# A change to a kernel

A Trainium2 kernel in raw Bass. Each change is traced through the code before it is run; then its result is given, and at the end why.

## The inputs

From the reference program:

~~~python
kernel_name = 'mk_perceiver_d1_seqx_r8_c9f770'
~~~

The reference program's inputs, by name, type and shape:

~~~text
x: float32 [4, 128, 128]
ctx_1024: float32 [4, 2048, 128]
L0_xattn_rel_pos_emb: float32 [32, 16]
L0_xattn_sa_norm_g: float32 [6, 128]
L0_xattn_sa_wq: float32 [6, 128, 1024]
L0_xattn_sa_wkv: float32 [6, 128, 128]
L0_xattn_sa_wo: float32 [6, 1024, 128]
L0_xattn_sa_out_g: float32 [6, 128]
L0_xattn_sa_null_kv: float32 [6, 2, 64]
L0_xattn_ca_norm_g: float32 [6, 128]
L0_xattn_ca_wq: float32 [6, 128, 1024]
L0_xattn_ca_wkv: float32 [6, 128, 128]
L0_xattn_ca_wo: float32 [6, 1024, 128]
L0_xattn_ca_out_g: float32 [6, 128]
L0_xattn_ca_null_kv: float32 [6, 2, 64]
L0_xattn_ff_norm_g: float32 [6, 128]
L0_xattn_ff_w1: float32 [6, 128, 1024]
L0_xattn_ff_w2: float32 [6, 512, 128]
L0_xattn_final_g: float32 [128]
L0_xattn_proj_w: float32 [128, 128]
L0_attn_ln_w: float32 [128]
L0_attn_ln_b: float32 [128]
L0_attn_wq: float32 [16, 128, 8]
L0_attn_wk: float32 [16, 128, 8]
L0_attn_wv: float32 [16, 128, 8]
L0_attn_wo: float32 [128, 128]
L0_ffn_wf: float32 [128, 128]
L0_ffn_uf: float32 [128, 128]
L0_ffn_bf: float32 [128]
L0_ffn_wi: float32 [128, 128]
L0_ffn_ui: float32 [128, 128]
L0_ffn_bi: float32 [128]
L0_ffn_wc: float32 [128, 128]
L0_ffn_uc: float32 [128, 128]
L0_ffn_bc: float32 [128]
L0_ffn_wo: float32 [128, 128]
L0_ffn_uo: float32 [128, 128]
L0_ffn_bo: float32 [128]
L0_ffn_in_c: float32 [128]
~~~

## The kernel

This version passes the check below. Parts that the changes do not touch are left out, as marked.

~~~python
from contextlib import ExitStack
import concourse.bass as bass
from concourse import mybir
ALU = mybir.AluOpType
# ... lines 5 to 10 stand in the diff
M = 2048
KT_N = M // 128
FF = 512
NBUCK = 32
EPS = 1e-5
GH = 4
NG = H // GH
QCOL = GH * N
UNIT = 1024.0
SIM_SCALE = 16.0 / (UNIT * UNIT)
RUNS = L * B
# ... lines 22 to 28 stand in the diff
C_FINAL, C_LNW, C_LNB, C_BF, C_BI, C_BC, C_INC = range(7)
class Links:
    def __init__(self, eng, sem, base):
        self.eng, self.sem, self.base, self.k = eng, sem, base, 0
    def __call__(self, ins):
        self.k += 1
        ins.then_inc(self.sem, 1)
        self.eng.wait_ge(self.sem, self.base + self.k)
def build(nc, x, ctxT, wpack, gcols, gout, null_k, null_v, tail_w, tail_cols, bo, emb,
          c_pack, out):
    with ExitStack() as ctx:
        def sb(name, shape, dt=F32):
            return ctx.enter_context(nc.sbuf_tensor(name, shape, dt))
# ... lines 42 to 44 left out
        def sem(name):
            if name not in sems:
                sems[name] = ctx.enter_context(nc.semaphore(name))
            return sems[name]
        def dram(name, shape):
            return nc.dram_tensor(name, shape, F32, kind="Internal").ap()
        psS = psum("psS", [128, SLOTS, 512])
        psO = psum("psO", [128, 2, 512])
        psA = psum("psA", [128, 512])
        psL = psum("psL", [128, 2, 512])
# ... lines 55 to 62 left out
        sinT = C[:, 544:576]
        hmask = C[:, 576:592]
        ident16 = sb("ident16", [128, 128], F16)
        emb_sb = sb("emb_sb", [NBUCK, H])
# ... lines 67 to 75 stand in the diff
        x_in = sb("x_in", [128, B, D])
        xs = sb("xs", [128, B, D])
        class Rows:
            def __init__(self, tag):
# ... lines 80 to 87 left out
        front = Rows("front")
        back = Rows("back")
# ... lines 90 to 100 left out
        QT = sb("QT", [128, 2, H * N], F16)
        KTs = sb("KTs", [128, 2, 128], F16)
        Vs = sb("Vs", [128, 128])
        ctx_sb = sb("ctx_sb", [128, M])
        kraw = sb("kraw", [128, KT_N, DH])
        ksq = sb("ksq", [128, KT_N, DH])
# ... lines 107 to 113 stand in the diff
        nks = sb("nks", [2 * L, 3, DH], F16)
        NKC = sb("NKC", [128, 2, 2 * L], F16)
        nkcs = sb("nkcs", [128, 2], F16)
        nkc = sb("nkc", [128, 2, 2], F16)
        rows_sb = sb("rows_sb", [33, H * N])
        E0 = rows_sb[0:1, :]
        NV = rows_sb[32:33, 0:2 * L * 128].rearrange("p (l d) -> p l d", d=128)
        nvs = sb("nvs", [1, 128])
# ... lines 122 to 143 stand in the diff
        block = ctx.enter_context(nc.Block())
        FRONT_LINKS, BACK_LINKS = 18, 11
# ... lines 146 to 176 stand in the diff
            def window(core, back, front):
                for s in range(STEPS_ALL):
                    if core is not None and core_step is not None:
                        core_step(s, *core)
                    for name in plan.get(s, ()):
                        part = {"b": back, "f": front, "e": core}[name[0]]
                        if part is not None:
                            stages[name](*part)
            window(None, None, (0, 0))
            window((0, 0), None, (1, 1))
            with eng.Fori(0, (RUNS - 2) // 2) as k:
                window((k * 2 + 1, 1), (k * 2, 0), (k * 2 + 2, 0))
                window((k * 2 + 2, 0), (k * 2 + 1, 1), (k * 2 + 3, 1))
            window((RUNS - 1, 1), (RUNS - 2, 0), None)
            window(None, (RUNS - 1, 1), None)
        @block.sync
        def _(sp):
            for dst, src in ((C[:], c_pack), (emb_sb[:], emb), (gcol[:], gcols), (nk[:], null_k),
# ... lines 195 to 202 stand in the diff
            sp.dma_start(bias0, ET[0:H, 384:512]).then_inc(sem("bias_out"), 16)
            sp.wait_ge(sem("bias_out"), 48)
            for i in range(2):
                sp.dma_start(toeplitz[i].rearrange("p (h n) -> p h n", n=N),
# ... lines 207 to 228 stand in the diff
            sp.wait_ge(sem("out"), 16 * B)
        @block.gpsimd
        def _(pool):
            nc.gpsimd.memset(neghalf[:], -0.5).then_inc(sem("pool_consts"), 1)
            nc.gpsimd.memset(Vs[:, DH:128], 1.0).then_inc(sem("pool_consts"), 1)
# ... lines 234 to 239 left out
                nc.gpsimd.tensor_tensor(out_, in_, neghalf[0:out_.shape[0], 0:width], ALU.pow).then_inc(sem(done), 1)
            power(rn[0:12, 0:1], ssc[0:12, 0:1], 1, "null_ss", 1, "null_rn")
            pool.wait_ge(sem("ET_exp"), 4)
# ... lines 243 to 249 stand in the diff
                return lambda n, par: power(rows.rstd[:], rows.ve[:], 1, tag + "_var", n + 1, tag + "_rstd")
            def head_power(tag, width):
                return lambda n, par: power(rn[:, 0:width], ssc[:, 0:width], width, tag + "_ss", n + 1, tag + "_rn")
            drive(pool, PLAN_POOL, {
                "f_sa": row_power(front, "sa"), "f_sa_q": head_power("sa", 17), "f_out": row_power(front, "sao"),
# ... lines 255 to 261 left out
        def _(dve):
            nc_v = nc.vector
            def layernorm(link, rows, tag, n, src, dst):
# ... lines 265 to 267 left out
                nc_v.tensor_scalar(rows.ve[:], rows.mv[:, 1:2], EPS, None, ALU.add).then_inc(sem(tag + "_var"), 1)
# ... lines 269 to 276 left out
            nc_v.tensor_scalar(ssc[0:12, 0:1], ss[0:12, 0:1], 1e-24, 1.0 / (UNIT * UNIT), ALU.max, ALU.mult).then_inc(sem("null_ss"), 1)
# ... lines 278 to 281 left out
            nc_v.tensor_tensor(nks[:, 1, :], nkn[:], nks[:, 0, :], ALU.subtract).then_inc(sem("null_split"), 1)
            dve.wait_ge(sem("null_T"), 1)
            nc_v.tensor_copy(NKC[:], psLh[0][:, 0:2, 0:2 * L]).then_inc(sem("NKC"), 1)
# ... lines 285 to 288 left out
            src, dst = 512, 640
            shift = 1
            while shift < N:
# ... lines 292 to 294 left out
                src, dst = dst, src
                shift *= 2
            nc_v.tensor_copy(ET[0:H, 256:384], ET[0:H, src:src + N]).then_inc(sem("bias_ready"), 1)
            nc_v.tensor_tensor(ET[0:H, 384:512], ET[0:H, 128:256], ET[0:H, src:src + N], ALU.subtract).then_inc(sem("bias_ready"), 1)
            for g in range(4):
                dve.wait_ge(sem("flip_mm"), g + 1)
                dve.wait_ge(sem("bias_in"), 64)
                nc_v.tensor_tensor(ET[:, g * 512:(g + 1) * 512], psFour[g],
                                   rowmax[:, g * 512:(g + 1) * 512], ALU.subtract).then_inc(sem("ET_sub"), 1)
            dve.wait_ge(sem("x_in"), 16)
            dve.wait_ge(sem("pool_consts"), POOL_CONSTS)
# ... lines 306 to 313 stand in the diff
            def norms(tag, heads):
                def stage(n, par):
                    dve.wait_ge(sem(tag + "_sq"), n + 1)
                    links["front"](nc_v.tensor_reduce(ss[:, 0:heads], qsq[:, 0:heads, :], AX_X, ALU.add))
                    nc_v.tensor_tensor(ssc[:, 0:heads], ss[:, 0:heads], tiny[:, 0:heads], ALU.max).then_inc(sem(tag + "_ss"), 1)
                return stage
            def split(tag, heads):
                def stage(n, par):
                    dve.wait_ge(sem(tag + "_rn"), n + 1)
                    nc_v.tensor_tensor(qn[:, 0:heads, :], qraw[:, 0:heads, :],
                                       rn[:, 0:heads].unsqueeze(2).broadcast_to([128, heads, DH]), ALU.mult).then_inc(sem(tag + "_qn"), 1)
# ... lines 325 to 334 stand in the diff
            def turned(rows, tag, k, src):
                def stage(n, par):
# ... lines 337 to 353 stand in the diff
                link(nc_v.tensor_scalar(front.x[:], xs[:, n % B, :], 1.0, None, ALU.mult))
                link(nc_v.tensor_scalar(nkcs[:], NKC[:, :, n // B], 1.0, None, ALU.mult))
                link(nc_v.tensor_scalar(nvs[:], NV[:, n // B, :], 1.0, None, ALU.mult))
                link(nc_v.tensor_scalar(nkc[:, par], NKC[:, :, n // B + L], 1.0, None, ALU.mult))
                nc_v.tensor_scalar(nv[:, par], NV[:, n // B + L, :], 1.0, None, ALU.mult).then_inc(sem("null_ready"), 1)
            def f_rot(n, par):
# ... lines 360 to 366 left out
                links["front"](nc_v.tensor_tensor(pb[:, :, :, 1], pairs[:, :, :, 0], sinb[:, :, :, 1], ALU.mult))
                nc_v.tensor_tensor(first, rota, rotb, ALU.add).then_inc(sem("sa_rot"), 1)
            def f_KT_sa(n, par):
                dve.wait_ge(sem("sa_kT"), n + 1)
                nc_v.tensor_copy(KTs[:], psLh[0][:, 0:2, :]).then_inc(sem("sa_KT"), 1)
            def weigh(g, null):
                def stage(n, par):
                    if null:
                        dve.wait_ge(sem("sa_nexp"), n * NG + g + 1)
                        nc_v.tensor_tensor(Psn[:, g % 2, :], Psn[:, g % 2, :], E0[:, g * QCOL:(g + 1) * QCOL], ALU.mult).then_inc(sem("sa_np"), 1)
                    else:
                        dve.wait_ge(sem("sa_exp"), n * NG + g + 1)
# ... lines 379 to 393 stand in the diff
                links["front"](nc_v.tensor_reduce(ss[:, 0:16], ksq[:], AX_X, ALU.add))
                nc_v.tensor_scalar(ssc[:, 0:16], ss[:, 0:16], 1e-24 / (UNIT * UNIT), None, ALU.max).then_inc(sem("kv_ss"), 1)
            def f_ksplit(n, par):
                dve.wait_ge(sem("kv_rn"), n + 1)
                nc_v.tensor_tensor(kn[:], kraw[:], rn[:, 0:16].unsqueeze(2).broadcast_to([128, 16, DH]), ALU.mult).then_inc(sem("kv_kn"), 1)
                dve.wait_ge(sem("kv_hi"), n + 1)
                nc_v.tensor_tensor(ks[:, :, 1, :], kn[:], ks[:, :, 0, :], ALU.subtract).then_inc(sem("kv_lo"), 1)
            def f_KT(part):
                def stage(n, par):
                    dve.wait_ge(sem("kv_T"), n * 4 + 2 * part + 2)
                    ins = nc_v.tensor_copy(KT[:, par, part, 1024:2048], psLh[1].rearrange("p t c -> p (t c)"))
                    ins.then_inc(sem("kv_KT_v"), 1)
                    if part == 1:
                        assert links["front"].k == FRONT_LINKS, links["front"].k
                return stage
            def b_out(n, par):
# ... lines 410 to 416 stand in the diff
                dve.wait_ge(sem("ff_exp"), n + 1)
                link(nc_v.tensor_scalar(eg1[:], eg[:], 1.0, None, ALU.add))
                link(nc_v.reciprocal(hu[:], eg1[:]))
                nc_v.tensor_tensor(eg1[:], psA[:], hu[:], ALU.mult).then_inc(sem("ff_silu"), 1)
            def b_act(n, par):
                dve.wait_ge(sem("ff_up"), n + 1)
                nc_v.tensor_tensor(hu[:], psA[:], eg1[:], ALU.mult).then_inc(sem("ff_act"), 1)
            def b_end(n, par):
                dve.wait_ge(sem("ff_w2"), n + 1)
                links["back"](nc_v.tensor_tensor(xs[:, n % B, :], back.x[:], psA[:, 0:D], ALU.add))
                assert links["back"].k == BACK_LINKS, links["back"].k
            stages = {
                "f_begin": f_begin, "f_norm_sa": lambda n, par: norm_rows(links["front"], front, "sa", n),
                "f_xnT_sa": turned(front, "sa", 0, psL[:, 0, 0:128]), "f_rot": f_rot, "f_ss_sa": norms("sa", 17),
                "f_split_sa": split("sa", 17), "f_KT_sa": f_KT_sa, "f_out": f_out,
                "f_xnT_ca": turned(front, "ca", 1, psL[:, 0, 0:128]), "f_ss_ca": norms("ca", 16),
                "f_split_ca": split("ca", 16), "f_kss": f_kss, "f_ksplit": f_ksplit,
                "b_out": b_out, "b_xnT": turned(back, "ff", 2, psA[:, 0:128]), "b_silu": b_silu, "b_act": b_act, "b_end": b_end,
            }
# ... lines 436 to 447 stand in the diff
                link(nc_v.tensor_reduce(ss[:, 0:1], front.x[:], AX_X, ALU.max))
                link(nc_v.reciprocal(ssc[:, 0:1], ss[:, 0:1]))
                link(nc_v.tensor_scalar(front.x[:], front.x[:], ssc[:, 0:1], None, ALU.mult))
                layernorm(link, front, "fin", b, front.x[:], front.xn[:]).then_inc(sem("fin_xn"), 1)
                dve.wait_ge(sem("fin_xT"), b + 1)
                dve.wait_ge(sem("tail_in"), 48)
                nc_v.tensor_scalar(front.xnT[:], psA[:, 0:128], TC[:, C_FINAL:C_FINAL + 1], None, ALU.mult).then_inc(sem("fin_xnT"), 1)
# ... lines 455 to 457 left out
                layernorm(link, front, "y2", b, yb, front.xn[:]).then_inc(sem("y2_xn"), 1)
                link(nc_v.tensor_tensor(front.x[:], front.x[:], yb, ALU.add))
                dve.wait_ge(sem("y2_xT"), b + 1)
                nc_v.tensor_scalar(front.xnT[:], psA[:, 0:128], TC[:, C_LNW:C_LNW + 1], TC[:, C_LNB:C_LNB + 1], ALU.mult, ALU.add).then_inc(sem("y2_xnT"), 1)
# ... lines 462 to 465 left out
                nc_v.tensor_tensor(tkm, tk.unsqueeze(1).broadcast_to([128, H, N]),
                                   hmask.unsqueeze(2).broadcast_to([128, H, N]), ALU.mult).then_inc(sem("t_km"), 1)
                dve.wait_ge(sem("t_s"), b + 1)
                for c in range(4):
                    ins = nc_v.scalar_tensor_tensor(out=ts[:, 4 * c:4 * c + 4, :], in0=psFour[c].rearrange("p (h t) -> p h t", t=N),
# ... lines 471 to 474 left out
                nc_v.tensor_tensor(ts, ts, ss[:, 0:H].unsqueeze(2).broadcast_to([128, H, N]), ALU.subtract).then_inc(sem("t_sub"), 1)
# ... lines 476 to 478 left out
                for c in range(2, 4):
                    dve.wait_ge(sem("t_pT"), b * 4 + c + 1)
                    nc_v.tensor_copy(tkm[:, 4 * c:4 * c + 4, :].rearrange("p h t -> p (h t)"), psFour[c]).then_inc(sem("t_pT_v"), 1)
                dve.wait_ge(sem("t_pv"), b + 1)
                nc_v.tensor_tensor(front.xn[:].rearrange("p (h e) -> p h e", e=8), psA[:, 0:128].rearrange("p (h e) -> p h e", e=8),
                                   rn[:, 0:H].unsqueeze(2).broadcast_to([128, H, 8]), ALU.mult).then_inc(sem("t_o"), 1)
                dve.wait_ge(sem("t_oT"), b + 1)
                nc_v.tensor_copy(front.xnT[:], psL[:, 0, 0:128]).then_inc(sem("t_oT_sb"), 1)
# ... lines 487 to 489 left out
                layernorm(link, front, "z", b, front.x[:], front.xn[:]).then_inc(sem("z_xn"), 1)
# ... lines 491 to 494 left out
            nc_v.tensor_copy(cT, TC[:, C_INC:C_INC + 1].broadcast_to([128, 128])).then_inc(sem("c_ready"), 1)
            for t in range(B):
# ... lines 497 to 501 left out
                nc_v.tensor_tensor(cT, cf, ig, ALU.add).then_inc(sem("c_ready"), 1)
            for t in range(B):
                dve.wait_ge(sem("y_tanh"), t + 1)
                nc_v.tensor_tensor(x_in[:, t, :], x_in[:, t, :], hy[:, t, :], ALU.add).then_inc(sem("y_ready"), 1)
        @block.scalar
        def _(act):
            nc_a = nc.scalar
            act.wait_ge(sem("bias_in"), 64)
            nc_a.activation(E0, E0, ACT.Exp).then_inc(sem("E0_ready"), 1)
            for g in range(4):
                act.wait_ge(sem("ET_sub"), g + 1)
# ... lines 513 to 525 stand in the diff
                    if heads == 17:
                        nc_a.activation(ks_self[:, 128:192], qn[:, 16, :], ACT.Copy)
                    nc_a.activation(qs[:, 0:heads, 0, :], qn[:, 0:heads, :], ACT.Copy).then_inc(sem(tag + "_hi"), 1)
                return stage
            def queries(tag):
                def stage(n, par):
                    dst = QTs[:] if tag == "sa" else QT[:, par]
                    for i in range(2):
                        act.wait_ge(sem(tag + "_qT"), n * 2 + i + 1)
                        nc_a.activation(dst[:, i * 1024:(i + 1) * 1024], psLh[i].rearrange("p t c -> p (t c)"), ACT.Copy).then_inc(sem(tag + "_QT"), 1)
# ... lines 536 to 538 left out
            def f_raw_sa(n, par):
                act.wait_ge(sem("sa_proj"), n * 3 + 1)
                nc_a.activation(qraw[:, 16, :], psL[:, 1, 0:DH], ACT.Copy)
                nc_a.activation(Vs[:, 0:DH], psL[:, 1, DH:128], ACT.Copy).then_inc(sem("sa_raw"), 1)
                act.wait_ge(sem("sa_proj"), n * 3 + 2)
                raw(0, psL[:, 0, :]).then_inc(sem("sa_raw"), 1)
            def f_raw_sa2(n, par):
                act.wait_ge(sem("sa_proj"), n * 3 + 3)
                raw(1, psL[:, 1, :]).then_inc(sem("sa_raw"), 1)
            def f_raw_ca(n, par):
                for i in range(2):
                    act.wait_ge(sem("ca_proj"), n * 2 + i + 1)
                    raw(i, psL[:, i, :]).then_inc(sem("ca_raw"), 1)
            def f_sq_sa(n, par):
                act.wait_ge(sem("sa_rot"), n + 1)
                nc_a.activation(qsq[:], qraw[:], ACT.Square, scale=1.0 / UNIT).then_inc(sem("sa_sq"), 1)
            def f_sq_ca(n, par):
                act.wait_ge(sem("ca_raw"), n * 2 + 2)
                nc_a.activation(qsq[:, 0:16, :], qraw[:, 0:16, :], ACT.Square, scale=1.0 / UNIT).then_inc(sem("ca_sq"), 1)
            def self_exp(g, null):
                def stage(n, par):
                    if null:
                        act.wait_ge(sem("sa_nqk"), n * NG + g + 1)
# ... lines 562 to 568 left out
                    act.wait_ge(sem("kv_v"), n * 4 + t + 1)
# ... lines 570 to 572 left out
            def f_ksq(n, par):
                act.wait_ge(sem("kv_raw"), n * 4 + 4)
                nc_a.activation(ksq[:], kraw[:], ACT.Square, scale=1.0 / UNIT).then_inc(sem("kv_sq"), 1)
            def f_khi(n, par):
                act.wait_ge(sem("kv_kn"), n + 1)
                for a in (0, 2):
                    ins = nc_a.activation(ks[:, :, a, :], kn[:], ACT.Copy)
# ... lines 580 to 585 left out
            def b_exp(n, par):
                act.wait_ge(sem("ff_gate"), n + 1)
                nc_a.activation(eg[:], psA[:], ACT.Exp, scale=-1.0).then_inc(sem("ff_exp"), 1)
            def b_hT(n, par):
                act.wait_ge(sem("ff_hT"), n + 1)
                nc_a.activation(hT[:], psA[:], ACT.Copy).then_inc(sem("ff_hT_sb"), 1)
            stages = {
# ... lines 593 to 620 left out
        def _(pe):
            mm = nc.tensor.matmul
# ... lines 623 to 625 left out
            for i in range(2):
                ins = nc.tensor.transpose(psLh[0][:, i, 0:2 * L], nks[:, i:i + 2].rearrange("p a d -> p (a d)"), ident16[0:2 * L, 0:2 * L])
            ins.then_inc(sem("null_T"), 1)
            mm(psL[0:H, 1, 0:N], emb_sb[:], onehot, start=True, stop=True).then_inc(sem("bias_mm"), 1)
            pe.wait_ge(sem("bias_in"), 64)
            for g in range(4):
                mm(psFour[g], flip, toeplitz[g // 2][:, (g % 2) * 512:(g % 2) * 512 + 512], start=True, stop=True).then_inc(sem("flip_mm"), 1)
            def turn_x(rows, tag, bank, n):
                pe.wait_ge(sem(tag + "_xn"), n + 1)
                nc.tensor.transpose(bank[:, 0:128], rows.xn[:], ident).then_inc(sem(tag + "_xT"), 1)
            def turn_q(tag):
                def stage(n, par):
                    pe.wait_ge(sem(tag + "_lo"), n + 1)
                    for i in range(2):
                        for h in range(8):
                            ins = nc.tensor.transpose(psLh[i][:, h, :], qs[:, 8 * i + h].rearrange("p a d -> p (a d)"), ident16[:])
                        ins.then_inc(sem(tag + "_qT"), 1)
                return stage
            def scores(bank, rows, keys, q):
                for part in range(2):
                    ins = mm(bank[0:rows, :], keys[part], q, start=(part == 0), stop=(part == 1))
                return ins
            def core_step(s, n, par):
                base = n * STEPS
                if s == 0:
                    pe.wait_ge(sem("ca_QT"), n * 2 + 2)
                    pe.wait_ge(sem("kv_KT_a"), n * 2 + 2)
                    pe.wait_ge(sem("kv_KT_v"), n * 2 + 2)
                    pe.wait_ge(sem("null_ready"), n + 1)
                    pe.wait_ge(sem("kv_v"), n * 4 + 4)
                if s < STEPS:
                    g, j = s // CA_N, s % CA_N
                    if s >= SLOTS:
                        pe.wait_ge(sem("ca_exp"), base + s - SLOTS + 1)
                    null = j == CA_N - 1
                    keys = [nkc[:, par, p:p + 1] if null else KT[:, par, p, 128 * j:128 * j + 128] for p in range(2)]
                    scores(psS[:, s % SLOTS, :], 1 if null else 128, keys, QT[:, par, g * QCOL:(g + 1) * QCOL]).then_inc(sem("ca_qk"), 1)
                s2 = s - AHEAD
# ... lines 664 to 686 stand in the diff
                    ins = nc.tensor.transpose(psLh[0][:, i, :], ks_self[:, DH * i:DH * i + 128], ident16[:])
                ins.then_inc(sem("sa_kT"), 1)
            def self_key(g):
                def stage(n, par):
# ... lines 691 to 697 stand in the diff
                def stage(n, par):
                    pe.wait_ge(sem("null_ready"), n + 1)
                    pe.wait_ge(sem("sa_exp"), n * NG + g + 1)
                    scores(psL[:, g % 2, :], 1, [nkcs[:, p:p + 1] for p in range(2)], QTs[:, g * QCOL:(g + 1) * QCOL]).then_inc(sem("sa_nqk"), 1)
                return stage
            def self_sum(g):
                def stage(n, par):
                    pe.wait_ge(sem("sa_p"), n * NG + g + 1)
                    pe.wait_ge(sem("sa_np"), n * NG + g + 1)
                    mm(psL[:, g % 2, :], Vs[:], Ps[:, g % 2, :], start=True, stop=False)
                    mm(psL[:, g % 2, :], nvs[:], Psn[:, g % 2, :], start=False, stop=True).then_inc(sem("sa_pv"), 1)
# ... lines 709 to 723 stand in the diff
                    if t >= 2:
                        pe.wait_ge(sem("kv_raw"), n * 4 + t - 1)
                    else:
                        pe.wait_ge(sem("ca_raw"), n * 2 + 2)
# ... lines 728 to 734 stand in the diff
                pe.wait_ge(sem("kv_raw"), n * 4 + 4)
                turn_q("ca")(n, par)
            def f_turn_k(part):
                def stage(n, par):
                    pe.wait_ge(sem("kv_lo"), n + 1)
                    for i in range(2):
# ... lines 741 to 744 left out
                        for t in range(8):
                            ins = nc.tensor.transpose(psLh[i][:, t, :], ks[:, 8 * i + t, part:part + 2, :].rearrange("p a d -> p (a d)"), ident16[:])
                        ins.then_inc(sem("kv_T"), 1)
# ... lines 748 to 757 stand in the diff
                    ins = nc.tensor.transpose(psA[:, c * 128:(c + 1) * 128], hu[:, c * 128:(c + 1) * 128], ident)
                ins.then_inc(sem("ff_hT"), 1)
# ... lines 760 to 766 stand in the diff
                "f_turn_sa": lambda n, par: turn_x(front, "sa", psL[:, 0, :], n), "f_proj_sa": f_proj_sa, "f_proj_sa2": f_proj_sa2,
                "f_turn_q_sa": turn_q("sa"), "f_turn_k_sa": f_turn_k_sa,
                "f_wo": project_out(psL[:, 0, :], oTs, "sa", "sao_wo", W_SAO),
                "f_turn_ca": lambda n, par: turn_x(front, "ca", psL[:, 0, :], n), "f_proj_ca": f_proj_ca, "f_turn_q_ca": f_turn_q_ca,
                "b_wo": project_out(psA[:], oT, "ca", "cao_wo", W_CAO),
# ... lines 772 to 782 left out
            def tail_w(k):
                return TW[:, k, :]
            pe.wait_ge(sem("tail_in"), 48)
            with pe.Fori(0, B) as b:
                turn_x(front, "fin", psA[:], b)
                pe.wait_ge(sem("fin_xnT"), b + 1)
                mm(psL[:, 0, 0:D], front.xnT[:], tail_w(T_PROJ), start=True, stop=True).then_inc(sem("fin_proj"), 1)
# ... lines 790 to 793 left out
                mm(psL[:, 0, 256:384], front.xnT[:], tail_w(T_V), start=True, stop=True).then_inc(sem("t_qkv"), 1)
                pe.wait_ge(sem("t_km"), b + 1)
                for c in range(4):
                    ins = mm(psFour[c], tq, tkm[:, 4 * c:4 * c + 4, :].rearrange("p h t -> p (h t)"), start=True, stop=True)
                ins.then_inc(sem("t_s"), 1)
                pe.wait_ge(sem("t_exp"), b + 1)
                for c in range(4):
                    for h in range(4 * c, 4 * c + 4):
                        ins = nc.tensor.transpose(psFour[c][:, (h % 4) * 128:(h % 4) * 128 + 128], ts[:, h, :], ident)
# ... lines 803 to 805 left out
                for h in range(H):
                    ins = mm(psA[:, 8 * h:8 * h + 8], tkm[:, h, :], tv[:, 8 * h:8 * h + 8], start=True, stop=True)
# ... lines 808 to 814 left out
            for t in range(B):
# ... lines 816 to 818 left out
                for k, (w, u) in enumerate(((T_WF, T_UF), (T_WI, T_UI), (T_WC, T_UC))):
                    mm(psA[:, 128 * k:128 * k + 128], tail_w(w), zT[:, t, :], start=True, stop=False)
                    ins = mm(psA[:, 128 * k:128 * k + 128], tail_w(u), cT, start=False, stop=True)
# ... lines 822 to 844 left out
def kernel(**inputs):
# ... lines 846 to 852 left out
    def rows(w, c):
# ... lines 854 to 881 left out
~~~

## The check

Each version is built for the chip and then run in the instruction-level simulator with its race detector on. The run must end, and the outputs must be finite and agree with the reference within bounds. A version can fail by a data race, a semaphore race, a deadlock, NaN or inf, wrong values, a read of memory that it has not written, or a refusal by the build. The simulator fills memory that was never written with NaN and refuses most reads of bytes that still belong to an earlier tile. The race detector takes semaphore waits and drains, with what follows from them, as order. Queue order serves between TensorE's matmuls and transposes, except in the row-tile case below; on another engine it does not order a compute instruction's write after an earlier compute instruction's read, whatever the distance. It also counts as data races, when nothing orders them, two engines on one PSUM bank and 32-partition quadrant, reads included; two matmuls from different row tiles of one tiling mode into one bank and quadrant; and two Pool instructions in which different Q7 cores both read or both write the same 16 partitions, the cores being counted from each operand's start partition. A wait on an engine's compute instruction covers its earlier compute instructions. Most reads of SBUF or PSUM bytes last written under another tensor's name are refused, padding included.

## Change 1, to the kernel above

~~~diff
--- before.py
+++ after.py
@@ -5,6 +5,7 @@
 ACT = mybir.ActivationFunctionType
 F32 = mybir.dt.float32
 F16 = mybir.dt.float16
+F32R = mybir.dt.float32r
 AX_X = mybir.AxisListType.X
 L, B, N, D = 6, 4, 128, 128
 H, DH, ROT = 16, 64, 32
@@ -22,7 +23,8 @@
 CA_N = KT_N + 1
 SLOTS = 3
 PSLOTS = 4
-AHEAD = 2
+HSLOTS = 5
+AHEAD = 4
 W_SAQ, W_SAKV, W_SAO, W_CAQ, W_CAKV, W_CAO, W_FF1, W_FF2, W_END = 0, 1024, 1152, 2176, 3200, 3328, 4352, 5376, 5888
 T_PROJ, T_Q, T_K, T_V, T_O, T_WF, T_WI, T_WC, T_UF, T_UI, T_UC, T_WO, T_UO = range(13)
 C_END = 592
@@ -67,9 +69,10 @@
         neghalf = sb("neghalf", [128, 17])
         tiny = sb("tiny", [128, 17])
         gcol = sb("gcol", [128, L, 3])
-        gout_b = sb("gout_b", [128, L, 2, D])
-        W = sb("W", [128, 2, W_END])
-        TW = sb("TW", [128, 13, 128])
+        W = sb("W", [128, W_END])
+        TW = W[:, 0:13 * 128].rearrange("p (k n) -> p k n", n=128)
+        gsa = sb("gsa", [128, D])
+        gca = sb("gca", [128, D])
         TC = sb("TC", [128, 7])
         bo_row = sb("bo_row", [1, 128])
         ones = sb("ones", [1, 128])
@@ -107,7 +110,7 @@
         kn = ksq
         ks = sb("ks", [128, KT_N, 3, DH], F16)
         KT = sb("KT", [128, 2, 2, M], F16)
-        V = sb("V", [128, 2, KT_N, 128])
+        V = sb("V", [128, 2, 2, KT_N, 128], F32R)
         nk = sb("nk", [2 * L, DH])
         nksq = sb("nksq", [2 * L, DH])
         nkn = sb("nkn", [2 * L, DH])
@@ -122,22 +125,24 @@
         nv = sb("nv", [1, 2, 128])
         ET = sb("ET", [128, H * N])
         P = sb("P", [128, PSLOTS, QCOL])
-        rden = sb("rden", [64, QCOL])
+        PH = sb("PH", [128, HSLOTS, QCOL], F32R)
+        PL = sb("PL", [128, HSLOTS, QCOL], F32R)
+        rden = sb("rden", [64, 2, N])
         oT = sb("oT", [128, H // 2, N])
         Ps = sb("Ps", [128, 2, QCOL])
         Psn = sb("Psn", [1, 2, QCOL])
-        rdens = sb("rdens", [64, QCOL])
+        rdens = sb("rdens", [64, 2, N])
         oTs = sb("oTs", [128, H // 2, N])
-        eg = sb("eg", [128, FF])
         eg1 = sb("eg1", [128, FF])
         hu = sb("hu", [128, FF])
         hT = sb("hT", [128, FF])
-        yb, tq, tk, tv, cT, cf, ig, fT, iT, gT = (W[:, 0, 128 * k:128 * k + 128] for k in range(10))
-        zT, hy = (W[:, 0, 1280 + 512 * k:1792 + 512 * k].rearrange("p (b d) -> p b d", d=D) for k in range(2))
-        ts = V[:, 0]
-        tkm = V[:, 1]
+        eg = hT
+        yb, tq, tk, tv, cT, cf, ig, fT, iT, gT = (W[:, W_CAO + 128 * k:W_CAO + 128 * k + 128] for k in range(10))
+        zT, hy = (W[:, W_FF1 + 512 + 512 * k:W_FF1 + 1024 + 512 * k].rearrange("p (b d) -> p b d", d=D) for k in range(2))
+        ts = ctx_sb[:].rearrange("p (h t) -> p h t", t=N)
+        tkm = ET[:].rearrange("p (h t) -> p h t", t=N)
         toeplitz = [kraw[:].rearrange("p a d -> p (a d)"), ksq[:].rearrange("p a d -> p (a d)")]
-        rowmax = V[:, 0].rearrange("p a b -> p (a b)")
+        rowmax = ctx_sb[:]
         biasW = dram("biasW", [H, 256])
         biasM = dram("biasM", [H, N])
         bias0 = dram("bias0", [H, N])
@@ -146,31 +151,37 @@
         POOL_CONSTS = 5
         TAIL_LINKS = 25
         STEPS = NG * CA_N
+        TILES = NG * KT_N
+        def tile(s):
+            return s // CA_N * KT_N + s % CA_N
         PLAN_PE = {
-            5: ["f_turn_sa"], 6: ["f_proj_sa"], 7: ["f_proj_sa2"], 8: ["b_wo"], 13: ["b_turn"], 14: ["f_turn_q_sa"],
-            15: ["f_turn_k_sa"], 16: ["b_gate"], 18: ["f_sk0"], 19: ["f_sk1"], 20: ["f_sn0"], 21: ["f_sn1"],
-            22: ["f_sv0"], 23: ["f_sv1"], 24: ["b_up"], 28: ["b_turn_h"], 29: ["f_sk2"], 30: ["f_sk3"],
-            31: ["f_sn2", "b_down"], 32: ["f_sn3"], 33: ["f_sv2"], 34: ["f_sv3"], 40: ["f_wo"], 44: ["f_turn_ca"],
-            45: ["f_proj_ca"], 47: ["f_kv0"], 48: ["f_kv1"], 50: ["f_kv2"], 51: ["f_kv3"], 55: ["f_turn_q_ca"],
-            61: ["f_turn_k0"], 63: ["f_turn_k1"],
+            5: ["f_turn_sa"], 6: ["f_proj_sa"], 7: ["f_proj_sa2"], 9: ["b_wo"], 14: ["b_turn"], 15: ["f_turn_q_sa"],
+            16: ["f_turn_k_sa"], 18: ["b_gate"], 19: ["f_sk0"], 20: ["f_sk1"], 21: ["f_sn0"], 22: ["f_sn1"],
+            23: ["f_sv0"], 24: ["f_sv1"], 25: ["b_up"], 29: ["b_turn_h"], 31: ["f_sk2", "b_down"], 32: ["f_sk3"],
+            33: ["f_sn2"], 34: ["f_sn3"], 35: ["f_sv2"], 36: ["f_sv3"], 42: ["f_wo"], 46: ["f_turn_ca"],
+            47: ["f_proj_ca"], 49: ["f_kv0"], 50: ["f_kv1"], 52: ["f_kv2"], 53: ["f_kv3"], 57: ["f_turn_q_ca"],
+            64: ["f_turn_k0"], 66: ["f_turn_k1"],
         }
         PLAN_ACT = {
-            7: ["f_raw_sa"], 8: ["f_raw_sa2"], 10: ["f_sq_sa"], 13: ["f_hi_sa"], 15: ["f_QT_sa"], 17: ["b_exp"],
-            19: ["f_se0"], 20: ["f_se1"], 21: ["f_sne0"], 22: ["f_sne1"], 29: ["b_hT"], 30: ["f_se2"], 31: ["f_se3"],
-            32: ["f_sne2"], 33: ["f_sne3"], 46: ["f_raw_ca"], 47: ["f_sq_ca"], 48: ["f_kraw0"], 49: ["f_kraw1"],
-            50: ["f_hi_ca"], 51: ["f_kraw2"], 52: ["f_kraw3"], 53: ["f_ksq"], 56: ["f_QT_ca"], 58: ["f_khi"],
-            62: ["f_KT0"], 64: ["f_KT1"],
+            7: ["f_raw_sa"], 8: ["f_raw_sa2"], 11: ["f_sq_sa"], 14: ["f_hi_sa"], 16: ["f_QT_sa"], 19: ["b_exp"],
+            20: ["f_se0"], 21: ["f_se1"], 22: ["f_sne0"], 23: ["f_sne1"], 30: ["b_hT"], 32: ["f_se2"], 33: ["f_se3"],
+            34: ["f_sne2"], 35: ["f_sne3"], 48: ["f_raw_ca"], 49: ["f_sq_ca"], 50: ["f_kraw0"], 51: ["f_kraw1"],
+            52: ["f_hi_ca"], 53: ["f_kraw2"], 54: ["f_kraw3"], 55: ["f_ksq"], 58: ["f_QT_ca"], 61: ["f_khi"],
+            65: ["f_KT0"], 67: ["f_KT1"],
         }
         PLAN_DVE = {
-            3: ["f_begin", "f_norm_sa"], 6: ["f_xnT_sa"], 9: ["f_rot"], 10: ["f_ss_sa", "b_out"], 12: ["f_split_sa"],
-            14: ["b_xnT"], 16: ["f_KT_sa"], 18: ["b_silu"], 20: ["f_sp0"], 21: ["f_sp1"], 22: ["f_snp0"],
-            23: ["f_snp1"], 24: ["f_sevac0"], 25: ["b_act", "f_sevac1"], 27: ["evac0"], 31: ["f_sp2"], 32: ["f_sp3"],
-            33: ["f_snp2"], 34: ["f_snp3", "b_end"], 35: ["f_sevac2"], 36: ["f_sevac3"], 41: ["f_out"], 42: ["evac1"],
-            45: ["f_xnT_ca"], 48: ["f_V0", "f_ss_ca"], 49: ["f_V1"], 50: ["f_split_ca"], 51: ["f_V2"], 52: ["f_V3"],
-            54: ["f_kss"], 57: ["f_ksplit"], 60: ["evac2"], 62: ["f_KT0"], 64: ["f_KT1"], 70: ["evac3"],
+            0: ["b_e12"], 1: ["b_e13"], 2: ["b_e14"], 3: ["b_e15", "f_begin"], 4: ["f_norm_sa"], 6: ["f_xnT_sa"],
+            10: ["f_rot"], 11: ["f_ss_sa", "b_out"], 13: ["f_split_sa"], 15: ["b_xnT"], 17: ["f_KT_sa"],
+            20: ["b_silu"], 21: ["f_sp0"], 22: ["f_sp1"], 23: ["f_snp0"], 24: ["f_snp1"], 25: ["f_se0", "f_se1"],
+            26: ["b_act", "f_se2", "f_se3"], 27: ["f_se4", "f_se5"], 28: ["f_se6", "f_se7"], 29: ["e0"], 30: ["e1"],
+            31: ["e2"], 32: ["e3"], 33: ["f_sp2"], 34: ["f_sp3"], 35: ["f_snp2", "b_end"], 36: ["f_snp3"],
+            37: ["f_se8", "f_se9"], 38: ["f_se10", "f_se11"], 39: ["f_se12", "f_se13"], 40: ["f_se14", "f_se15"],
+            43: ["f_out"], 44: ["e4"], 45: ["e5"], 46: ["e6"], 47: ["f_xnT_ca", "e7"], 50: ["f_V0", "f_ss_ca"],
+            51: ["f_V1"], 52: ["f_split_ca"], 53: ["f_V2"], 54: ["f_V3"], 56: ["f_kss", "e8"], 57: ["e9"], 58: ["e10"],
+            59: ["e11"], 60: ["f_ksplit"], 65: ["f_KT0"], 67: ["f_KT1"],
         }
         PLAN_POOL = {
-            3: ["f_sa"], 10: ["f_sa_q", "b_out", "b_ff"], 41: ["f_out", "f_ca"], 48: ["f_ca_q"], 54: ["f_kv"],
+            4: ["f_sa"], 11: ["f_sa_q", "b_out", "b_ff"], 43: ["f_out", "f_ca"], 50: ["f_ca_q"], 56: ["f_kv"],
         }
         STEPS_ALL = STEPS + AHEAD + 1
         def drive(eng, plan, stages, core_step=None):
@@ -195,8 +206,14 @@
                              (NV[:, :, 0:DH], null_v)):
                 sp.dma_start(dst, src).then_inc(sem("consts_in"), 16)
             sp.dma_start(x_in[:], x.rearrange("b p d -> p b d")).then_inc(sem("x_in"), 16)
-            sp.dma_start(gout_b[:], bass.AP(gout.tensor, 0, [[0, 128], [1, L * 2 * D]])).then_inc(sem("gout_in"), 16)
-            sp.dma_start(W[:, 0, :], wpack[0]).then_inc(sem("w_in"), 16)
+            def front_weights(l):
+                sp.dma_start(W[:, 0:W_CAO], wpack[l, :, 0:W_CAO]).then_inc(sem("w_front"), 16)
+                sp.dma_start(gsa[:], gout[l, 0].partition_broadcast(128)).then_inc(sem("w_front"), 16)
+            def back_weights(l):
+                sp.dma_start(W[:, W_CAO:W_END], wpack[l, :, W_CAO:W_END]).then_inc(sem("w_back"), 16)
+                sp.dma_start(gca[:], gout[l, 1].partition_broadcast(128)).then_inc(sem("w_back"), 16)
+            front_weights(0)
+            back_weights(0)
             sp.wait_ge(sem("bias_ready"), 2)
             sp.dma_start(biasW, ET[0:H, 0:256]).then_inc(sem("bias_out"), 16)
             sp.dma_start(biasM, ET[0:H, 256:384]).then_inc(sem("bias_out"), 16)
@@ -207,22 +224,25 @@
                              bass.AP(biasW.tensor, 256 * (H // 2) * i, [[1, 128], [256, H // 2], [1, N]])).then_inc(sem("bias_in"), 16)
             sp.dma_start(rowmax, bass.AP(biasM.tensor, 0, [[0, 128], [1, H * N]])).then_inc(sem("bias_in"), 16)
             sp.dma_start(E0, bass.AP(bias0.tensor, 0, [[0, 1], [1, H * N]])).then_inc(sem("bias_in"), 16)
-            sp.dma_start(W[:, 1, :], wpack[1]).then_inc(sem("w_in"), 16)
-            sp.dma_start(TW[:], tail_w).then_inc(sem("tail_in"), 16)
             sp.dma_start(TC[:], tail_cols).then_inc(sem("tail_in"), 16)
             sp.dma_start(bo_row[:], bo).then_inc(sem("tail_in"), 16)
+            sp.wait_ge(sem("ET_sub"), 4)
             sp.dma_start(ctx_sb[:], ctxT[0]).then_inc(sem("ctx_in"), 16)
             def context(n):
                 sp.wait_ge(sem("kv_proj"), n * 4)
                 sp.dma_start(ctx_sb[:], ctxT[n % B]).then_inc(sem("ctx_in"), 16)
-            context(1)
-            with sp.Fori(0, L - 2) as l:
-                for b in range(2, B + 2):
-                    context(l * B + b)
-                sp.wait_ge(sem("ff_w2"), (l + 1) * B)
-                sp.dma_start(W[:, l % 2, :], wpack[l + 2]).then_inc(sem("w_in"), 16)
-            with sp.Fori((L - 2) * B + 2, RUNS) as n:
+            for n in range(1, B):
                 context(n)
+            with sp.Fori(1, L) as l:
+                context(l * B)
+                front_weights(l)
+                context(l * B + 1)
+                sp.wait_ge(sem("ff_w2"), l * B)
+                back_weights(l)
+                context(l * B + 2)
+                context(l * B + 3)
+            sp.wait_ge(sem("kv_proj"), RUNS * 4)
+            sp.dma_start(TW, tail_w).then_inc(sem("tail_in"), 16)
             for b in range(B):
                 sp.wait_ge(sem("y_ready"), b + 1)
                 sp.dma_start(out[b], x_in[:, b, :]).then_inc(sem("out"), 16)
@@ -243,7 +263,8 @@
             nc.gpsimd.affine_select(out=ET[:].rearrange("p (h i) -> p h i", h=H), in_=ET[:].rearrange("p (h i) -> p h i", h=H),
                                     compare_op=ALU.is_ge, fill=0.0, base=0, pattern=[[0, H], [1, N]],
                                     channel_multiplier=-1).then_inc(sem("ET_ready"), 1)
-            nc.gpsimd.memset(V[:, :, :, DH:128], 1.0).then_inc(sem("V_ones"), 1)
+            for k in range(2):
+                nc.gpsimd.memset(V[:, :, k, :, DH:128].bitcast(F32), 1.0 - k).then_inc(sem("V_ones"), 1)
             for b in range(B):
                 power(front.rstd[:], front.ve[:], 1, "in_var", b + 1, "in_rstd")
             def row_power(rows, tag):
@@ -306,8 +327,7 @@
             for b in range(B):
                 setup(layernorm(setup, front, "in", b, x_in[:, b, :], xs[:, b, :]))
             dve.wait_ge(sem("ET_ready"), 1)
-            dve.wait_ge(sem("V_ones"), 1)
-            dve.wait_ge(sem("gout_in"), 16)
+            dve.wait_ge(sem("V_ones"), 2)
             links = {}
             def begin(which, n, per):
                 links[which] = Links(dve, sem("dve_" + which), n * per)
@@ -325,10 +345,10 @@
                     dve.wait_ge(sem(tag + "_hi"), n + 1)
                     nc_v.tensor_tensor(qs[:, 0:heads, 1, :], qn[:, 0:heads, :], qs[:, 0:heads, 0, :], ALU.subtract).then_inc(sem(tag + "_lo"), 1)
                 return stage
-            def out_norm(link, rows, tag, n, src, kind):
+            def out_norm(link, rows, tag, n, src, gain):
                 dve.wait_ge(sem(tag + "_wo"), n + 1)
                 link(layernorm(link, rows, tag, n, src, rows.xn[:]))
-                link(nc_v.tensor_tensor(rows.xn[:], rows.xn[:], gout_b[:, n // B, kind, :], ALU.mult))
+                link(nc_v.tensor_tensor(rows.xn[:], rows.xn[:], gain[:], ALU.mult))
                 link(nc_v.tensor_tensor(rows.x[:], rows.x[:], rows.xn[:], ALU.add))
             def norm_rows(link, rows, tag, n):
                 layernorm(link, rows, tag, n, rows.x[:], rows.xn[:]).then_inc(sem(tag + "_xn"), 1)
@@ -337,17 +357,20 @@
                     dve.wait_ge(sem(tag + "_xT"), n + 1)
                     nc_v.tensor_scalar(rows.xnT[:], src, gcol[:, n // B, k:k + 1], None, ALU.mult).then_inc(sem(tag + "_xnT"), 1)
                 return stage
-            def evacuate(tag, n, g, bank, rd, dst, pv_at):
+            def evacuate(tag, n, h, bank, rd, dst, pv_at):
                 dve.wait_ge(sem(tag + "_pv"), pv_at)
-                if g > 0:
-                    dve.wait_ge(sem(tag + "_o"), (n * NG + g) * 2)
-                nc_v.reciprocal(rd[:], bank[64:128, :]).then_inc(sem(tag + "_rden"), 1)
-                dve.wait_ge(sem(tag + "_rden"), n * NG + g + 1)
-                o4 = bank[0:64, :].rearrange("p (c t n) -> p c t n", t=2, n=N)
-                r4 = rd[:].rearrange("p (c t n) -> p c t n", t=2, n=N)
-                for par in range(2):
-                    nc_v.tensor_tensor(dst[64 * par:64 * par + 64, 2 * g:2 * g + 2, :], o4[:, :, par, :], r4[:, :, par, :],
-                                       ALU.mult).then_inc(sem(tag + "_o"), 1)
+                cols = slice((h % GH) * N, (h % GH + 1) * N)
+                if h >= 2:
+                    dve.wait_ge(sem(tag + "_o"), n * H + h - 1)
+                nc_v.reciprocal(rd[:, h % 2, :], bank[64:128, cols]).then_inc(sem(tag + "_rden"), 1)
+                dve.wait_ge(sem(tag + "_rden"), n * H + h + 1)
+                half = 64 * (h % 2)
+                nc_v.tensor_tensor(dst[half:half + 64, h // 2, :], bank[0:64, cols], rd[:, h % 2, :], ALU.mult).then_inc(sem(tag + "_o"), 1)
+            def core_step(s, n, par):
+                if s >= STEPS or s % CA_N == CA_N - 1:
+                    return
+                dve.wait_ge(sem("ca_hi"), n * TILES + tile(s) + 1)
+                nc_v.tensor_tensor(PL[:, s % HSLOTS, :], P[:, s % PSLOTS, :], PH[:, s % HSLOTS, :], ALU.subtract).then_inc(sem("ca_lo"), 1)
             def f_begin(n, par):
                 begin("front", n, FRONT_LINKS)
                 link = links["front"]
@@ -379,15 +402,18 @@
                         nc_v.tensor_tensor(Ps[:, g % 2, :], Ps[:, g % 2, :], ET[:, g * QCOL:(g + 1) * QCOL], ALU.mult).then_inc(sem("sa_p"), 1)
                 return stage
             def f_out(n, par):
-                out_norm(links["front"], front, "sao", n, psL[:, 0, 0:D], 0)
+                out_norm(links["front"], front, "sao", n, psL[:, 0, 0:D], gsa)
                 link = links["front"]
                 link(nc_v.tensor_scalar(xs[:, n % B, :], front.x[:], 1.0, None, ALU.mult))
                 norm_rows(link, front, "ca", n)
             def f_V(t):
                 def stage(n, par):
                     dve.wait_ge(sem("kv_proj"), n * 4 + t + 1)
-                    nc_v.tensor_copy(V[:, par, 4 * t:4 * t + 4, 0:DH],
-                                     psL[:, t % 2, :].rearrange("p (a c) -> p a c", c=128)[:, :, DH:128]).then_inc(sem("kv_v"), 1)
+                    v = psL[:, t % 2, :].rearrange("p (a c) -> p a c", c=128)[:, :, DH:128]
+                    high = V[:, par, 0, 4 * t:4 * t + 4, 0:DH]
+                    nc_v.tensor_copy(high, v).then_inc(sem("kv_vh"), 1)
+                    dve.wait_ge(sem("kv_vh"), n * 4 + t + 1)
+                    nc_v.tensor_tensor(V[:, par, 1, 4 * t:4 * t + 4, 0:DH], v, high, ALU.subtract).then_inc(sem("kv_v"), 1)
                 return stage
             def f_kss(n, par):
                 dve.wait_ge(sem("kv_sq"), n + 1)
@@ -410,7 +436,7 @@
                 begin("back", n, BACK_LINKS)
                 link = links["back"]
                 link(nc_v.tensor_scalar(back.x[:], xs[:, n % B, :], 1.0, None, ALU.mult))
-                out_norm(link, back, "cao", n, psA[:, 0:D], 1)
+                out_norm(link, back, "cao", n, psA[:, 0:D], gca)
                 norm_rows(link, back, "ff", n)
             def b_silu(n, par):
                 link = links["back"]
@@ -436,12 +462,14 @@
             for g in range(NG):
                 stages[f"f_sp{g}"] = weigh(g, False)
                 stages[f"f_snp{g}"] = weigh(g, True)
-                stages[f"f_sevac{g}"] = lambda n, par, g=g: evacuate("sa", n, g, psL[:, g % 2, :], rdens, oTs, n * NG + g + 1)
-                stages[f"evac{g}"] = lambda n, par, g=g: evacuate("ca", n, g, psO[:, g % 2, :], rden, oT, (n * NG + g + 1) * CA_N)
                 stages[f"f_V{g}"] = f_V(g)
             for part in range(2):
                 stages[f"f_KT{part}"] = f_KT(part)
-            drive(dve, PLAN_DVE, stages)
+            for h in range(H):
+                stages[f"f_se{h}"] = lambda n, par, h=h: evacuate("sa", n, h, psL[:, h // GH % 2, :], rdens, oTs, n * NG + h // GH + 1)
+                stages[f"b_e{h}" if h >= H - GH else f"e{h}"] = lambda n, par, h=h: evacuate(
+                    "ca", n, h, psO[:, h // GH % 2, :], rden, oT, (n * NG + h // GH + 1) * CA_N)
+            drive(dve, PLAN_DVE, stages, core_step)
             with dve.Fori(0, B) as b:
                 link = Links(dve, sem("dve_tail"), b * TAIL_LINKS)
                 link(nc_v.tensor_scalar(front.x[:], xs[:, b, :], 1.0, None, ALU.mult))
@@ -513,13 +541,22 @@
                 nc_a.activation(ET[:, g * 512:(g + 1) * 512], ET[:, g * 512:(g + 1) * 512], ACT.Exp).then_inc(sem("ET_exp"), 1)
             act.wait_ge(sem("E0_ready"), 1)
             def core_step(s, n, par):
-                if s >= STEPS:
-                    return
-                rows = 1 if s % CA_N == CA_N - 1 else 128
-                act.wait_ge(sem("ca_qk"), n * STEPS + s + 1)
-                if s >= PSLOTS:
-                    act.wait_ge(sem("ca_pv"), n * STEPS + s - PSLOTS + 1)
-                nc_a.activation(P[0:rows, s % PSLOTS, :], psS[0:rows, s % SLOTS, :], ACT.Exp, scale=SIM_SCALE).then_inc(sem("ca_exp"), 1)
+                if s < STEPS:
+                    rows = 1 if s % CA_N == CA_N - 1 else 128
+                    act.wait_ge(sem("ca_qk"), n * STEPS + s + 1)
+                    if s >= PSLOTS:
+                        old = s - PSLOTS
+                        if old % CA_N == CA_N - 1:
+                            act.wait_ge(sem("ca_pv"), n * STEPS + old + 1)
+                        else:
+                            act.wait_ge(sem("ca_lo"), n * TILES + tile(old) + 1)
+                    nc_a.activation(P[0:rows, s % PSLOTS, :], psS[0:rows, s % SLOTS, :], ACT.Exp, scale=SIM_SCALE).then_inc(sem("ca_exp"), 1)
+                t = s - 1
+                if 0 <= t < STEPS and t % CA_N < CA_N - 1:
+                    act.wait_ge(sem("ca_exp"), n * STEPS + t + 1)
+                    if t >= HSLOTS:
+                        act.wait_ge(sem("ca_pv"), n * STEPS + t - HSLOTS + 1)
+                    nc_a.activation(PH[:, t % HSLOTS, :], P[:, t % PSLOTS, :], ACT.Copy).then_inc(sem("ca_hi"), 1)
             def halves(tag, heads):
                 def stage(n, par):
                     act.wait_ge(sem(tag + "_qn"), n + 1)
@@ -664,23 +701,27 @@
                 if 0 <= s2 < STEPS:
                     g, j = s2 // CA_N, s2 % CA_N
                     if j == 0 and (g >= 2 or not isinstance(n, int) or n > 0):
-                        pe.wait_ge(sem("ca_o"), n * NG * 2 + 2 * (g - 1))
-                    pe.wait_ge(sem("ca_exp"), base + s2 + 1)
+                        pe.wait_ge(sem("ca_o"), n * H + GH * (g - 1))
                     if j < CA_N - 1:
-                        ins = mm(psO[:, g % 2, :], V[:, par, j, :], P[:, s2 % PSLOTS, :], start=(j == 0), stop=False)
+                        pe.wait_ge(sem("ca_hi"), n * TILES + tile(s2) + 1)
+                        mm(psO[:, g % 2, :], V[:, par, 0, j, :], PH[:, s2 % HSLOTS, :], start=(j == 0), stop=False)
+                        mm(psO[:, g % 2, :], V[:, par, 1, j, :], PH[:, s2 % HSLOTS, :], start=False, stop=False)
+                        pe.wait_ge(sem("ca_lo"), n * TILES + tile(s2) + 1)
+                        ins = mm(psO[:, g % 2, :], V[:, par, 0, j, :], PL[:, s2 % HSLOTS, :], start=False, stop=False)
                     else:
+                        pe.wait_ge(sem("ca_exp"), base + s2 + 1)
                         ins = mm(psO[:, g % 2, :], nv[:, par], P[0:1, s2 % PSLOTS, :], start=False, stop=True)
                     ins.then_inc(sem("ca_pv"), 1)
-            def weights(n, a, b):
-                return W[:, (n // B) % 2, a:b]
+            def weights(a, b):
+                return W[:, a:b]
             def f_proj_sa(n, par):
-                pe.wait_ge(sem("w_in"), (n // B + 1) * 16)
+                pe.wait_ge(sem("w_front"), (n // B + 1) * 32)
                 pe.wait_ge(sem("sa_xnT"), n + 1)
-                mm(psL[:, 1, 0:128], front.xnT[:], weights(n, W_SAKV, W_SAKV + 128), start=True, stop=True).then_inc(sem("sa_proj"), 1)
-                mm(psL[:, 0, :], front.xnT[:], weights(n, W_SAQ, W_SAQ + 512), start=True, stop=True).then_inc(sem("sa_proj"), 1)
+                mm(psL[:, 1, 0:128], front.xnT[:], weights(W_SAKV, W_SAKV + 128), start=True, stop=True).then_inc(sem("sa_proj"), 1)
+                mm(psL[:, 0, :], front.xnT[:], weights(W_SAQ, W_SAQ + 512), start=True, stop=True).then_inc(sem("sa_proj"), 1)
             def f_proj_sa2(n, par):
                 pe.wait_ge(sem("sa_raw"), n * 3 + 1)
-                mm(psL[:, 1, :], front.xnT[:], weights(n, W_SAQ + 512, W_SAQ + 1024), start=True, stop=True).then_inc(sem("sa_proj"), 1)
+                mm(psL[:, 1, :], front.xnT[:], weights(W_SAQ + 512, W_SAQ + 1024), start=True, stop=True).then_inc(sem("sa_proj"), 1)
             def f_turn_k_sa(n, par):
                 pe.wait_ge(sem("sa_QT"), n * 2 + 1)
                 for i in range(2):
@@ -691,7 +732,7 @@
                     pe.wait_ge(sem("sa_QT"), n * 2 + 2)
                     pe.wait_ge(sem("sa_KT"), n + 1)
                     if g >= 2:
-                        pe.wait_ge(sem("sa_o"), n * NG * 2 + 2 * (g - 1))
+                        pe.wait_ge(sem("sa_o"), n * H + GH * (g - 1))
                     scores(psL[:, g % 2, :], 128, [KTs[:, p, :] for p in range(2)], QTs[:, g * QCOL:(g + 1) * QCOL]).then_inc(sem("sa_qk"), 1)
                 return stage
             def self_null(g):
@@ -709,15 +750,17 @@
                 return stage
             def project_out(bank, o, tag, done, w):
                 def stage(n, par):
-                    pe.wait_ge(sem(tag + "_o"), n * NG * 2 + 2 * NG)
+                    if tag == "ca":
+                        pe.wait_ge(sem("w_back"), (n // B + 1) * 32)
+                    pe.wait_ge(sem(tag + "_o"), (n + 1) * H)
                     for c in range(H // 2):
-                        ins = mm(bank[:, 0:D], o[:, c, :], weights(n, w + c * D, w + (c + 1) * D), start=(c == 0), stop=(c == H // 2 - 1))
+                        ins = mm(bank[:, 0:D], o[:, c, :], weights(w + c * D, w + (c + 1) * D), start=(c == 0), stop=(c == H // 2 - 1))
                     ins.then_inc(sem(done), 1)
                 return stage
             def f_proj_ca(n, par):
                 pe.wait_ge(sem("ca_xnT"), n + 1)
                 for i in range(2):
-                    mm(psL[:, i, :], front.xnT[:], weights(n, W_CAQ + 512 * i, W_CAQ + 512 * i + 512), start=True, stop=True).then_inc(sem("ca_proj"), 1)
+                    mm(psL[:, i, :], front.xnT[:], weights(W_CAQ + 512 * i, W_CAQ + 512 * i + 512), start=True, stop=True).then_inc(sem("ca_proj"), 1)
             def f_kv(t):
                 def stage(n, par):
                     pe.wait_ge(sem("ctx_in"), n * 16 + 16)
@@ -728,7 +771,7 @@
                     for a in range(4):
                         k = 4 * t + a
                         ins = mm(psL[:, t % 2, a * 128:(a + 1) * 128], ctx_sb[:, k * 128:(k + 1) * 128],
-                                 weights(n, W_CAKV, W_CAKV + 128), start=True, stop=True)
+                                 weights(W_CAKV, W_CAKV + 128), start=True, stop=True)
                     ins.then_inc(sem("kv_proj"), 1)
                 return stage
             def f_turn_q_ca(n, par):
@@ -748,10 +791,10 @@
                 return stage
             def b_gate(n, par):
                 pe.wait_ge(sem("ff_xnT"), n + 1)
-                mm(psA[:], back.xnT[:], weights(n, W_FF1 + 512, W_FF1 + 1024), start=True, stop=True).then_inc(sem("ff_gate"), 1)
+                mm(psA[:], back.xnT[:], weights(W_FF1 + 512, W_FF1 + 1024), start=True, stop=True).then_inc(sem("ff_gate"), 1)
             def b_up(n, par):
                 pe.wait_ge(sem("ff_silu"), n + 1)
-                mm(psA[:], back.xnT[:], weights(n, W_FF1, W_FF1 + 512), start=True, stop=True).then_inc(sem("ff_up"), 1)
+                mm(psA[:], back.xnT[:], weights(W_FF1, W_FF1 + 512), start=True, stop=True).then_inc(sem("ff_up"), 1)
             def b_turn_h(n, par):
                 pe.wait_ge(sem("ff_act"), n + 1)
                 for c in range(4):
@@ -760,7 +803,7 @@
             def b_down(n, par):
                 pe.wait_ge(sem("ff_hT_sb"), n + 1)
                 for c in range(4):
-                    ins = mm(psA[:, 0:D], hT[:, c * 128:(c + 1) * 128], weights(n, W_FF2 + c * D, W_FF2 + (c + 1) * D),
+                    ins = mm(psA[:, 0:D], hT[:, c * 128:(c + 1) * 128], weights(W_FF2 + c * D, W_FF2 + (c + 1) * D),
                              start=(c == 0), stop=(c == 3))
                 ins.then_inc(sem("ff_w2"), 1)
             stages = {
~~~

### Trace

1. The diff, hunk by hunk.
- F32R is added, AHEAD goes from 2 to 4 and HSLOTS is 5.
- W becomes one copy of 5888 columns and TW becomes W columns 0..1663. gout_b gives way to gsa and gca.
- V gains a high/low axis in F32R. PH and PL (5 slots each) are new, rden and rdens shrink, and eg aliases hT.
- Tail scratch moves to W from W_CAO, ctx_sb and ET. rowmax moves to ctx_sb.
- PLAN_PE, PLAN_ACT, PLAN_DVE and PLAN_POOL are renumbered, and `tile(s)` is added.
- SP gets w_front and w_back, new context loops and a late TW load. Pool makes two memsets of V.
- DVE: per-head `evacuate`, a new `core_step` (ca_hi, ca_lo), split f_V (kv_vh), out_norm with a gain tensor.
- ACT: the exp waits on ca_lo and a copy P to PH increments ca_hi.
- PE: three F32R matmuls per tile, new ca_o and sa_o counts, and W reads without a layer index.

2. Space in bytes per partition. Removed: W 23552, TW 6656, gout_b 6144, eg 2048, rden and rdens 2048 together, a total of 40448. Added: V 16384, PH and PL 20480, gsa and gca 1024, a total of 37888. The net is -2560, so space closes.

3. Is W overwritten while it is read? `front_weights(l)` follows `context(l * B)`, which waits kv_proj >= 16l. f_kv3 of run 4l-1 is the last reader of columns 0..3327. For l=1 this is kv_proj 16, run 3. gsa is read in f_out, before ca_xn, ca_xnT and that run's kv_proj. `back_weights(l)` waits `ff_w2 >= l * B`, after b_down of run 4l-1, and gca's read in b_out precedes ff_xn. PE waits for (n // B + 1) * 32, the full count of two DMAs. The TW load waits kv_proj 96. Tail scratch: yb to gT cover 3328..4607, zT and hy cover 4864..5887, and TW ends at 1664. These are disjoint.

4. Are the contexts complete? The Python loop gives 1..3 and the Fori l=1..5 gives 4..23. rowmax is read by the ET_sub instructions, and SP waits `ET_sub` 4 before loading ctx_sb. That closes.

5. P slot reuse. STEPS = 68 and TILES = 64. Exp(s) writes P slot s % 4. For s=7, old=3 and the wait is ca_lo 64n+4; that subtraction reads P after ca_hi, so the ACT read is covered too. For s=20, old=16 is a null step and ca_pv 68n+17 covers it. For s < 4, ca_qk of the new run follows ca_pv 67 of the old run on PE. The Trainium skill's TensorE page says that matmuls complete in program order, so this closes.

6. PH and PL reuse. ACT at t=5 waits ca_pv 68n+1 before writing slot 0. At t=21, t-5=16 is null and the wait also covers t=11, the slot's former user. For t < 5, ca_qk covers the previous run. PL's write waits ca_hi, so it inherits the same wait. PE waits both ca_hi and ca_lo before its reads. No race is found.

7. V operands. f_V writes high, waits kv_vh, and then writes the low part. Padding columns 64..127 get 1.0 for k=0 and 0.0 for k=1, through a F32 view of the same tensor. The split sum is V_hi·PH + V_lo·PH + V_hi·PL, and the denominator is PH + PL. That agrees. `gout[l, 0]` depends on the shape set in lines left out of `kernel`.

8. evacuate. Head h waits ca_o 16n+h-1 for h >= 2, which is the product of head h-2, the former user of rd[:, h % 2]. PE at g=0 waits ca_o 16n-4, meaning heads through 11 of the previous run. At g=1 it waits 16n, met by b_e15 at DVE step 3. PE needs the latter at s = 17+4 = 21. That closes.

9. The new DVE core_step ties the DVE queue to the plans. Which steps does it need? Within `window`, `core_step(s, *core)` comes first and the stages of `plan.get(s, ())` follow. DVE at step s waits `ca_hi` n*TILES + tile(s) + 1. ACT issues that copy under `t = s - 1`, so at its step s+1, after the exp of s+1. That exp waits `ca_qk` n*STEPS + s + 2, which PE increments in its core_step of s+1, after every PE stage planned at steps up to s. So a PE stage at step p that needs a DVE stage at step d requires d < p, unless d is a null step.

10. Apply that to the front chain. PE 5 f_turn_sa needs DVE 4: fine. DVE 6 f_xnT_sa needs PE 5: fine. PE 6 f_proj_sa has `pe.wait_ge(sem("sa_xnT"), n + 1)`, and its producer is f_xnT_sa in PLAN_DVE at step 6. Here d = p = 6.

11. By hand in `window((0, 0), None, (1, 1))`, the first window with a core:
- PE, step 6: qk(6) and pv(2) are issued, then f_proj_sa waits sa_xnT >= 2. Only run 0 has incremented it, so the value is 1.
- DVE, step 6: core_step(6) waits ca_hi >= 7 before it can reach f_xnT_sa, the second increment of sa_xnT.
- ACT: hi(5) at step 6 gives ca_hi = 6. At step 7 the exp waits ca_qk >= 8, and hi(6) stands behind it.
- PE has issued qk(0..6), so ca_qk = 7. qk(7) is in PE step 7, behind f_proj_sa.

12. Can anything else break the cycle? Only turned(front, "sa", ...) increments sa_xnT, and the ca_hi increment printed is the single ACT one. Step 6 is not a null step (6 % 17 = 6), so the early return does not apply. Deeper PH slots or AHEAD do not help, because the exp of step 7 precedes the copy of step 6 in ACT's program. The first window has core None and passes, so the stall appears in the second. The line passing PE's core_step to drive is left out, but its signature is the one that `window` calls.

13. Some other places. PE 47 f_proj_ca waits ca_xnT, and DVE 47 holds f_xnT_ca; 47 % 17 = 13, so the same cycle would recur. DVE 4 to PE 5, DVE 15 to PE 18, DVE 17 to PE 19, DVE 20 to PE 25, DVE 26 to PE 29 and DVE 60 to PE 64 all have d < p. ACT 14 f_hi_sa needs DVE 13, also fine.

14. Weighing. Buffer reuse, weights and arithmetic close where printed. The four-way wait at step 6 of the second window (PE on sa_xnT, DVE on ca_hi, ACT on ca_qk, PE's qk(7) behind its own wait) holds on every schedule. It comes before any result is written. The forecast is a deadlock; the residual doubt lies in builder checks on F32R and in unseen lines.

Verdict before the run: it deadlocks (chance of passing: 4 in 100).

### Result

The version read memory that it had not written, or went out of bounds.

~~~text
RuntimeError: Attempt to read data for sbuf tensor P (id: 63) accessed memory that's uninitialized
~~~

## Why change 1 failed

Another version passed the same check. Against the failing version:

~~~diff
--- before.py
+++ after.py
@@ -367,10 +367,11 @@
                 half = 64 * (h % 2)
                 nc_v.tensor_tensor(dst[half:half + 64, h // 2, :], bank[0:64, cols], rd[:, h % 2, :], ALU.mult).then_inc(sem(tag + "_o"), 1)
             def core_step(s, n, par):
-                if s >= STEPS or s % CA_N == CA_N - 1:
+                t = s - 2
+                if not 0 <= t < STEPS or t % CA_N == CA_N - 1:
                     return
-                dve.wait_ge(sem("ca_hi"), n * TILES + tile(s) + 1)
-                nc_v.tensor_tensor(PL[:, s % HSLOTS, :], P[:, s % PSLOTS, :], PH[:, s % HSLOTS, :], ALU.subtract).then_inc(sem("ca_lo"), 1)
+                dve.wait_ge(sem("p_hi"), n * TILES + tile(t) + 1)
+                nc_v.tensor_tensor(PL[:, t % HSLOTS, :], P[:, t % PSLOTS, :], PH[:, t % HSLOTS, :], ALU.subtract).then_inc(sem("p_lo"), 1)
             def f_begin(n, par):
                 begin("front", n, FRONT_LINKS)
                 link = links["front"]
@@ -549,14 +550,14 @@
                         if old % CA_N == CA_N - 1:
                             act.wait_ge(sem("ca_pv"), n * STEPS + old + 1)
                         else:
-                            act.wait_ge(sem("ca_lo"), n * TILES + tile(old) + 1)
+                            act.wait_ge(sem("p_lo"), n * TILES + tile(old) + 1)
                     nc_a.activation(P[0:rows, s % PSLOTS, :], psS[0:rows, s % SLOTS, :], ACT.Exp, scale=SIM_SCALE).then_inc(sem("ca_exp"), 1)
                 t = s - 1
                 if 0 <= t < STEPS and t % CA_N < CA_N - 1:
                     act.wait_ge(sem("ca_exp"), n * STEPS + t + 1)
                     if t >= HSLOTS:
                         act.wait_ge(sem("ca_pv"), n * STEPS + t - HSLOTS + 1)
-                    nc_a.activation(PH[:, t % HSLOTS, :], P[:, t % PSLOTS, :], ACT.Copy).then_inc(sem("ca_hi"), 1)
+                    nc_a.activation(PH[:, t % HSLOTS, :], P[:, t % PSLOTS, :], ACT.Copy).then_inc(sem("p_hi"), 1)
             def halves(tag, heads):
                 def stage(n, par):
                     act.wait_ge(sem(tag + "_qn"), n + 1)
@@ -703,10 +704,10 @@
                     if j == 0 and (g >= 2 or not isinstance(n, int) or n > 0):
                         pe.wait_ge(sem("ca_o"), n * H + GH * (g - 1))
                     if j < CA_N - 1:
-                        pe.wait_ge(sem("ca_hi"), n * TILES + tile(s2) + 1)
+                        pe.wait_ge(sem("p_hi"), n * TILES + tile(s2) + 1)
                         mm(psO[:, g % 2, :], V[:, par, 0, j, :], PH[:, s2 % HSLOTS, :], start=(j == 0), stop=False)
                         mm(psO[:, g % 2, :], V[:, par, 1, j, :], PH[:, s2 % HSLOTS, :], start=False, stop=False)
-                        pe.wait_ge(sem("ca_lo"), n * TILES + tile(s2) + 1)
+                        pe.wait_ge(sem("p_lo"), n * TILES + tile(s2) + 1)
                         ins = mm(psO[:, g % 2, :], V[:, par, 0, j, :], PL[:, s2 % HSLOTS, :], start=False, stop=False)
                     else:
                         pe.wait_ge(sem("ca_exp"), base + s2 + 1)
~~~

The rule comes from the code: `sem(name)` returns one semaphore per name. ACT's `halves` already increments `sem(tag + "_hi")` and DVE's `split` increments `sem(tag + "_lo")`. With tag `ca` these are `ca_hi` and `ca_lo`, the names the change gives the P/PH/PL handshake.

In `window(None, None, (0, 0))`, `f_hi_ca` and `f_split_ca` of run 0 raise each to 1. In the next window DVE's `core_step` at s=0 waits `ca_hi` >= 0*64+0+1 = 1, which is already met. It reads `P[:, 0, :]` while exp(0), the first write of that slot, still has to follow the first scores on PE. The message names only P, so the reader is likely this subtraction: ACT's copy of P and PE's null read both wait on `ca_exp`.

The renames to `p_hi` and `p_lo` cure this. The shift to `t = s - 2` alone would not, since its first wait would still be for 1.

A chip would be harmed. The Trainium skill's architecture overview says that engines synchronise only through semaphores, and this one is satisfied by another producer, so PL could be formed from stale P and PH. In the passing kernel only the query split used the two names.

The trace in hindsight. Step 12 went wrong: "the ca_hi increment printed is the single ACT one". It searched for the literal name and missed `.then_inc(sem(tag + "_hi"), 1)` in `halves`. `split("ca", 16)`, which waits `sem(tag + "_hi")` and increments `sem(tag + "_lo")`, and `f_hi_ca` in PLAN_ACT showed the collision.

Step 11's count is false too. After hi(5), `ca_hi` is 6 copies plus run 0's increment, 7, so DVE's wait for 7 is met and the claimed stall does not close. Step 13's recurrence at 47 fails likewise: 45 copies plus 1 meet the wait for 46. Step 9's requirement d < p rests on the same count and is false here, since the extra increment lets DVE pass one copy early. Step 14 repeats both errors: the four-way wait does not hold, and buffer reuse does not close. Steps 5 and 6 trusted `ca_lo` and `ca_hi` as tile counts, and they were not.

The cycle would be real with separate names and no lag (not run). The passing version lacks it: DVE at step 6 then needs only hi(4).

To carry over. When a change adds a semaphore to a kernel that caches semaphores by name, expand every name built from a tag, such as `tag + "_hi"`, and compare it with the new literals before counting any wait.
